# A change to a kernel

A Trainium2 kernel in raw Bass. Each change is traced through the code before it is run; then its result is given, and at the end why.

## The inputs

The reference program's inputs, by name, type and shape:

~~~text
x: float32 [6250, 128]
src: int32 [100000]
dst: int32 [100000]
edge_attr_128: float32 [100000, 128]
edge_type_8: int32 [100000]
L0_gnn_W: float32 [128, 128]
L0_gnn_b: float32 [128]
L0_gnn_We: float32 [128, 128]
L0_gnn_be: float32 [128]
L1_gnn_q_w: float32 [128, 128]
L1_gnn_q_b: float32 [128]
L1_gnn_k_w: float32 [128, 128]
L1_gnn_v_w: float32 [128, 128]
L1_gnn_out_w: float32 [128, 128]
L1_gnn_out_b: float32 [128]
L1_gnn_g1: float32 [128]
L1_gnn_b1: float32 [128]
L1_gnn_lin1_w: float32 [512, 128]
L1_gnn_lin1_b: float32 [512]
L1_gnn_lin2_w: float32 [128, 512]
L1_gnn_lin2_b: float32 [128]
L1_gnn_g2: float32 [128]
L1_gnn_b2: float32 [128]
L2_gnn_W1: float32 [8, 128, 256]
L2_gnn_root1: float32 [128, 256]
L2_gnn_b1: float32 [256]
L2_gnn_W2: float32 [8, 256, 128]
L2_gnn_root2: float32 [256, 128]
L2_gnn_b2: float32 [128]
L3_gnn_Wq: float32 [128, 128]
L3_gnn_bq: float32 [128]
L3_gnn_Wk: float32 [128, 128]
L3_gnn_bk: float32 [128]
L3_gnn_Wv: float32 [128, 128]
L3_gnn_bv: float32 [128]
L3_gnn_Wskip: float32 [128, 128]
L3_gnn_bskip: float32 [128]
L3_gnn_Wgate: float32 [256, 128]
L3_gnn_Wfuse: float32 [128, 128]
~~~

## The kernel

This version passes the check below. Parts that the changes do not touch are left out, as marked.

~~~python
from contextlib import ExitStack
import concourse.bass as bass
from concourse import mybir
P = 128
D = 128
N = 6250
E = 100000
NW = 50
NP = NW * P
REST = N - (N // P) * P
LASTW = N // P
T = 832
TB = 7
TA = TB * P
EP, EC = 125, E // 125
RELS = 8
HS = 8
S = 16
NS = T // S
HID = 256
# ... lines 21 to 50 left out
def windows_of(nc, g, engine, first, count=4, at=TA, top=NW - 1):
    _, values = nc.values_load_multi_w_load_instructions(
        g.rows[0:1, bass.ds(first + at, count)], engines=(engine,), min_val=0, max_val=top,
        skip_runtime_bounds_check_because="tile_tables clamps every entry to this range")
    return values
def window_of(nc, g, engine, k):
    _, values = nc.values_load_multi_w_load_instructions(
        g.rows[0:1, bass.ds(k + 2 * TA, 1)], engines=(engine,), min_val=0, max_val=NW - 1,
        skip_runtime_bounds_check_because="the survey ranks the windows 0 to NW - 1")
    return values[0]
# ... lines 61 to 71 left out
    def sb(self, name, shape, dt=F32):
        return self.ctx.enter_context(self.nc.sbuf_tensor(f"{self.name}_{name}", shape, dt))
    def ps(self, name, shape=(P, 512), dt=F32):
        return self.ctx.enter_context(self.nc.psum_tensor(f"{self.name}_{name}", list(shape), dt))
def survey(nc, g, sem, a):
# ... lines 77 to 79 left out
    with Stage(nc, "sv") as st:
# ... lines 81 to 83 left out
        dsti, part = st.sb("dsti", [EP, EC], I32), st.sb("part", [EP, EC], I32)
# ... lines 85 to 100 left out
        pf, ps = st.ps("pf"), st.ps("ps")
# ... lines 102 to 257 left out
def tables(nc, g, sem, a, early, scratch):
# ... lines 259 to 261 left out
    K = NW // 5
    EVEN, LAY = 24, 30
    with Stage(nc, "od") as od:
        si, part = g.sources, od.sb("part", [EP, EC], I32)
# ... lines 266 to 269 left out
    with Stage(nc, "tb") as st:
# ... lines 271 to 280 left out
        ps = st.ps("ps")
        pt = [st.ps("pt0"), st.ps("pt1")]
# ... lines 283 to 290 left out
        slot, turn_of = {}, {}
# ... lines 292 to 294 left out
        with nc.Block() as block:
# ... lines 296 to 371 left out
            def _(pe):
                for i in range(GR):
                    pe.wait_ge(built, 2 * (i + 1))
                    for k in range(W):
                        mm = nc.tensor.matmul(ps[:, 0:NW], low[:, i % 2, :, k], high[:, i % 2, :, k],
# ... lines 377 to 476 left out
def sort_edges(nc, g, sem, src, dst, etype, attr):
    LO, HI = P, NW
    S = 4
    with Stage(nc, "so") as st:
        pay = st.sb("pay", [EP, EC, 4], I32)
        flat = st.sb("flat", [EP, 3, EC], I32)
        part = st.sb("part", [EP, EC], I32)
        digit, mask, run, pos, ones = (st.sb(k, [EP, EC]) for k in ("digit", "mask", "run", "pos", "ones"))
        posi = st.sb("posi", [EP, EC], I32)
        count, total, base = (st.sb(k, [EP, P]) for k in ("count", "total", "base"))
        before = st.sb("before", [EP, EP])
        pay_s, idx_s = st.sb("pay_s", [EP, S, 4], I32), st.sb("idx_s", [EP, S], I32)
        frow = st.sb("frow", [EP, S, D])
        ps, pb = st.ps("ps"), st.ps("pb")
        pld, numbered, counted, mm, placed, staged, passed, out = (
# ... lines 492 to 618 left out
        self.pt, self.po = st.ps("pt"), st.ps("po")
# ... lines 620 to 695 left out
        self.nc.scalar.activation(self.h_of(k), self.x_of(v), ACT.Relu, bias=self.shift[:, :],
                                  scale=self.rstd[:, :]).then_inc(self.normed, 1)
# ... lines 698 to 723 left out
def gather_nodes(nc, g, sem, name, table, index, coef, weights, biases, scale, queries):
    R = 32
    G = 4
    B = 6
    V = 4
    with Stage(nc, name) as st:
        rows = st.sb("rows", [P, R, D])
        sel = st.sb("sel", [P, V, G, P])
        ps = [st.ps(f"ps{b}") for b in range(B)]
        nodes = Nodes(nc, g, sem, st, name, weights, biases, False, scale, queries)
        gathered = [sem(f"{name}_g{r}") for r in range(R // G)]
        sel_made, summed, added = sem(name + "_sel"), sem(name + "_summed"), sem(name + "_added")
        with nc.Block() as block:
# ... lines 737 to 783 left out
            def _(dve):
                windows = []
                def make_sel(n):
                    if n >= V:
                        dve.wait_ge(summed, G * (n - V + 1))
                    for s in range(G):
                        t = n * G + s
                        ins = nc.vector.tensor_scalar(sel[:, n % V, s, :], g.iota[:, :], g.dloc[:, t:t + 1],
                                                      coef[:, t:t + 1], ALU.is_equal, ALU.mult)
                    ins.then_inc(sel_made, 1)
                def add(t):
                    if t % S == 0:
                        windows[:] = windows_of(nc, g, mybir.EngineType.DVE, t, S)
                    x = nodes.x_of(windows[t % S])
                    if t % 2 == 0:
                        dve.wait_ge(summed, t + 2)
                    if t >= 1:
                        dve.wait_ge(added, t)
                    nc.vector.tensor_tensor(x, x, ps[t % B][:, 0:D], ALU.add).then_inc(added, 1)
# ... lines 803 to 821 left out
def gather_first(nc, g, sem, a, queries, own):
    R = 16
    G = 4
    B = 4
    H = 8
# ... lines 827 to 831 left out
    with Stage(nc, "l0e") as st:
        rows = st.sb("rows", [P, R, 2 * D])
        sel = st.sb("sel", [P, 2, G, P])
# ... lines 835 to 839 left out
        deg, both, part, more, has = (st.sb("deg", [P, 1]), st.sb("both", [P, 2]), st.sb("part", [P, 2]), st.sb("more", [P, 1]),
# ... lines 841 to 848 left out
        ps = [st.ps(f"ps{b}") for b in range(B)]
# ... lines 850 to 866 left out
        with nc.Block() as block:
# ... lines 868 to 1005 left out
            def _(pe):
# ... lines 1007 to 1050 left out
                for k in range(3):
                    mm = nc.tensor.transpose(pv[:, k * D:(k + 1) * D], wraw[:, k * D:(k + 1) * D], g.ident[:, :])
# ... lines 1053 to 1063 left out
            def _(dve):
                c = Chain(dve, dv)
                def add(t, s, w):
                    dve.wait_ge(summed, t + 1)
                    reach(dve, added, t)
                    one = acc[:, bass.ds(w * W0, W0)]
                    nc.vector.tensor_tensor(one, one, ps[s][:, 0:W0], ALU.add).then_inc(added, 1)
# ... lines 1071 to 1082 left out
                def group(t0):
                    ws = held["ws"]
                    for s in range(G):
                        add(t0 + s, s, ws[s])
                def count(k, v):
                    reach(dve, scaled0, 2 * k)
                    reach(dve, rooted0, k)
                    base = 5 * k
                    nc.vector.tensor_reduce(deg[:, :], acc[:, bass.ds(v * W0 + 2 * D, RELS)], X, ALU.add).then_inc(degreed_step, 1)
                    dve.wait_ge(degreed_step, base + 1)
                    nc.vector.tensor_scalar(both[:, 0:1], deg[:, :], 1.0, None, ALU.max).then_inc(degreed_step, 1)
                    nc.vector.tensor_scalar(both[:, 1:2], deg[:, :], 1.0, None, ALU.add).then_inc(degreed_step, 1)
                    nc.vector.tensor_scalar(has[:, :], deg[:, :], 0.0, None, ALU.is_gt).then_inc(degreed_step, 1)
                    dve.wait_ge(degreed_step, base + 4)
                    nc.vector.reciprocal(part[:, :], both[:, :]).then_inc(degreed_step, 1)
                    dve.wait_ge(degreed_step, base + 5)
                    nc.vector.tensor_scalar(more[:, :], part[:, 1:2], 1.0, None, ALU.add).then_inc(degreed, 1)
# ... lines 1100 to 1209 left out
class Outputs:
    H = 2
# ... lines 1212 to 1250 left out
    def fetch(self, sp, j):
# ... lines 1252 to 1258 left out
        for i in range(2):
            at = self.window_rank(sp, i)
            sp.dma_start(self.pairs[j % 2][:, i, :, :].rearrange("p k f -> p (k f)"),
                         self.g.late_d[:, bass.ds(at * 2 * D, 2 * D)]).then_inc(self.landed[j % 2], 16)
# ... lines 1263 to 1267 left out
    def store(self, sp, k):
        if k == 0:
            sp.wait_ge(self.clamped, 1)
        if k < NW:
            v = windows_of(self.nc, self.g, mybir.EngineType.SP, k + P // 2, count=1, at=2 * TA, top=LASTW - 1)[0]
            sp.wait_ge(self.done, k + 1)
            sp.dma_start(self.out[bass.ds(v * P, P), :], self.res[:, k % 2, :]).then_inc(self.sent[k % 2], 16)
# ... lines 1275 to 1279 left out
        rows = min(P, N - v * P)
        sp.wait_ge(self.done, k + 1)
        sp.dma_start(self.out[v * P:v * P + rows, :], self.res[0:rows, k % 2, :]).then_inc(self.sent[k % 2], 16)
# ... lines 1283 to 1285 left out
    def share(self, act, k):
# ... lines 1287 to 1291 left out
        for h in range(self.H):
            at = h * (D // self.H)
            act.nop(nofuse=True)
            ins = nc.scalar.activation(self.z[:, at:at + D // self.H], self.acc[:, self.part(v, at, D // self.H)],
                                       ACT.Copy, scale=self.den[:, h:h + 1])
        ins.then_inc(self.evened, 1)
    def part(self, v, at, n):
        return bass.ds(v * self.AW + at, n) if not isinstance(v, int) else slice(v * self.AW + at, v * self.AW + at + n)
    def move(self, act, k):
# ... lines 1301 to 1303 left out
        self.nc.scalar.copy(self.ht[:, :], self.po[:, 0:D]).then_inc(self.moved, 1)
# ... lines 1305 to 1307 left out
    def squash(self, act, k):
        act.wait_ge(self.gated, k + 1)
        if k >= 1:
            act.wait_ge(self.weighed, k)
# ... lines 1312 to 1318 left out
    def mix(self, pe, k):
        pe.wait_ge(self.moved, k + 1)
# ... lines 1321 to 1349 left out
    def weigh(self, dve, k):
        dve.wait_ge(self.apart, k + 1)
        if k >= 1:
            dve.wait_ge(self.done, k)
        self.nc.vector.scalar_tensor_tensor(self.diff[:, 1, :], self.gates[:, 0, :], 1.0, self.diff[:, 0, :],
                                            ALU.add, ALU.mult).then_inc(self.weighed, 1)
    def finish(self, dve, k):
        dve.wait_ge(self.weighed, k + 1)
# ... lines 1358 to 1362 left out
def attention_edges(nc, g, sem, name, heads, queries, first, acc, aw, outputs=None):
    HD = D // heads
    G = 4
    GS = S // G
    R = 48
    RG = R // G
    V = 4
    own = 2 * heads if first else heads
    late = outputs is not None
    LAG = 7
    TB3 = 512 // aw
    NB = 2 if late else 3
    with Stage(nc, name) as st:
        o = outputs(st) if late else None
        rows = g.xh[:, 0:R * 2 * D].rearrange("p (r f) -> p r f", f=2 * D)
# ... lines 1378 to 1380 left out
        sel = st.sb("sel", [P, V, G, P])
# ... lines 1382 to 1388 left out
        both = st.sb("both", [P, 2 * P])
# ... lines 1390 to 1406 left out
        ps = [st.ps(f"ps{b}") for b in range(NB)]
        pw = [st.ps(f"pw{b}") for b in range(2)]
        px = [pw[b][:, 0:2 * P].rearrange("p (k s h) -> p k s h", k=2, h=HS) for b in range(2)]
# ... lines 1410 to 1419 left out
        def slot(t):
            return ps[t // TB3 % NB][:, t % TB3 * aw:(t % TB3 + 1) * aw]
        with nc.Block() as block:
# ... lines 1423 to 1459 left out
            def _(pe):
                held = {}
                def look_up(n):
                    if n % GS == 0:
                        held["ws"] = windows_of(nc, g, mybir.EngineType.PE, n * G, S)
                    ws = held["ws"][n % GS * G:n % GS * G + G]
# ... lines 1466 to 1468 left out
                    for i in range(G):
                        mm = nc.tensor.matmul(pq[n % 2][:, i * D:(i + 1) * D], wide[:, n // GS % 2, n % GS * G + i, :],
                                              queries[:, bass.ds(ws[i] * D, D)], start=True, stop=True)
                    mm.then_inc(looked, 1)
# ... lines 1473 to 1490 left out
                def turn_weights(b):
# ... lines 1492 to 1494 left out
                    mm = nc.tensor.transpose(px[b % 2][:, 0, :, :].rearrange("p s h -> p (s h)"), ex[:, :], g.ident[:, :])
                    if first:
                        pe.wait_ge(firsts, b + 1)
                        mm = nc.tensor.transpose(px[b % 2][:, 1, :, :].rearrange("p s h -> p (s h)"), mf[:, :], g.ident[:, :])
                    mm.then_inc(ex_turned, 1)
# ... lines 1500 to 1507 left out
                def sum_up(t):
                    n = t // G
                    if t % G == 0:
                        pe.wait_ge(weighted, n + 1)
                        pe.wait_ge(beside, n + 1)
                        pe.wait_ge(sel_made, n + 1)
                    if t >= TB3 * NB and t % TB3 == 0:
                        pe.wait_ge(added, t - TB3 * (NB - 1))
                    nc.tensor.matmul(slot(t), sel[:, n % V, t % G, :], ve[:, n % V, t % G, :],
                                     start=True, stop=True).then_inc(summed, 1)
# ... lines 1518 to 1569 left out
            def _(act):
                def widen(s):
# ... lines 1572 to 1574 left out
                    nc.scalar.copy(wide[:, s % 2, :, :], selt[:, s % 2, :, :]).then_inc(widened, 1)
# ... lines 1576 to 1588 left out
                def take_weights(b):
# ... lines 1590 to 1594 left out
                    nc.scalar.copy(weights[:, b % 2, 0:kinds, :, :], px[b % 2][:, 0:kinds, :, :]).then_inc(taken, 1)
                def widen_choice(n):
                    act.wait_ge(chosen, n + 1)
                    if n >= V:
                        act.wait_ge(summed, G * (n - V + 1))
                    nc.scalar.copy(sel[:, n % V, :, :], narrow[:, n % 2, :, :].rearrange("p n t -> p t n")).then_inc(sel_made, 1)
                def put_beside(n):
                    b = n // GS
                    act.wait_ge(taken, b + 1)
                    if n >= V:
                        act.wait_ge(summed, G * (n - V + 1))
                    k = n % GS * G
                    if first:
                        ins = nc.scalar.copy(ve[:, n % V, :, D:].rearrange("p i (k h) -> p i k h", k=2),
                                             weights[:, b % 2, :, k:k + G, :].rearrange("p k i h -> p i k h"))
                    else:
                        ins = nc.scalar.copy(ve[:, n % V, :, D:], weights[:, b % 2, 0, k:k + G, 0:heads])
                    ins.then_inc(beside, 1)
# ... lines 1613 to 1646 left out
            def _(dve):
                windows = {}
                def make_selt(s):
                    dve.wait_ge(local_in[s % 2], 16 * (s // 2 + 1))
                    if s >= 2:
                        dve.wait_ge(widened, s - 1)
                    nc.vector.tensor_scalar(selt[:, s % 2, :, :].rearrange("p s e -> p (s e)"), local[:, s % 2, :],
                                            g.tile_f[:, 0:1], None, ALU.is_equal).then_inc(selt_made, 1)
                def choose(n):
                    if n >= 2:
                        dve.wait_ge(sel_made, n - 1)
                    nc.vector.tensor_tensor(narrow[:, n % 2, :, :],
                                            dloc16[:, n * G:(n + 1) * G].unsqueeze(1).broadcast_to([P, P, G]),
                                            numbers[:, :, :], ALU.is_equal).then_inc(chosen, 1)
                def product(n):
# ... lines 1662 to 1666 left out
                    nc.vector.tensor_tensor(prod[:, n % 2, :, :], pq[n % 2][:, :].rearrange("p (s f) -> p s f", f=D),
                                            rows[:, r:r + G, D:], ALU.mult).then_inc(used, 1)
# ... lines 1669 to 1748 left out
                def scale_lead(b):
                    ws = windows_of(nc, g, mybir.EngineType.DVE, b * S)
                    windows.update({b * S + i: ws[i] for i in range(G)})
                    dve.wait_ge(factored, b + 1)
                    if b >= 1:
                        dve.wait_ge(added, S * b)
                    part = acc[:, bass.ds(ws[0] * aw, D)].rearrange("p (h d) -> p h d", h=heads)
                    nc.vector.tensor_tensor(part, part, factor[:, 0:heads].unsqueeze(2).broadcast_to([P, heads, HD]),
                                            ALU.mult).then_inc(scaled, 1)
                    part = acc[:, bass.ds(ws[0] * aw + D, own)]
                    nc.vector.tensor_tensor(part, part, factor[:, 0:own], ALU.mult).then_inc(scaled, 1)
                def weigh(n):
                    k, r = n % GS * G, n % RG * G
                    dve.wait_ge(taken, n // GS + 1)
                    if n >= V:
                        dve.wait_ge(summed, G * (n - V + 1))
                    nc.vector.tensor_tensor(ve[:, n % V, :, 0:D].rearrange("p s (h d) -> p s h d", h=heads),
                                            rows[:, r:r + G, 0:D].rearrange("p s (h d) -> p s h d", h=heads),
                                            px[n // GS % 2][:, 0, k:k + G, 0:heads].unsqueeze(3).broadcast_to([P, G, heads, HD]),
                                            ALU.mult).then_inc(weighted, 1)
                def add(t):
                    if t not in windows:
                        ws = windows_of(nc, g, mybir.EngineType.DVE, t)
                        windows.update({t + i: ws[i] for i in range(G)})
                    w = windows.pop(t)
                    dve.wait_ge(summed, min(T, t // TB3 * TB3 + TB3))
                    if t % S == 0:
                        dve.wait_ge(scaled, 2 * (t // S) + 2)
                    if t >= 1:
                        dve.wait_ge(added, t)
                    part = acc[:, bass.ds(w * aw, aw)]
                    nc.vector.tensor_tensor(part, part, slot(t), ALU.add).then_inc(added, 1)
# ... lines 1781 to 1785 left out
                nc.vector.tensor_copy(numbers[:, :, :], g.iota[:, :].unsqueeze(2).broadcast_to([P, P, G])).then_inc(ready, 1)
                nc.vector.tensor_copy(dloc16[:, :], g.dloc[:, 0:T]).then_inc(ready, 1)
# ... lines 1788 to 1792 left out
                for s in range(NS + 3):
# ... lines 1794 to 1845 left out
                    if has_z:
                        add(S * z)
                        weigh(GS * z + 1)
# ... lines 1849 to 1851 left out
                    if has_k and k >= 1:
                        o.weigh(dve, k - 1)
# ... lines 1854 to 1870 left out
                    if has_z:
                        add(S * z + 5)
                        weigh(GS * z + 2)
# ... lines 1874 to 1881 left out
                    if has_z:
                        add(S * z + 7)
                        if z + 1 < NS:
                            choose(GS * z + 4)
                if late:
                    dve.wait_ge(added, T)
                    for k in range(NS + 2 - LAG, o.EACH):
                        if k >= NS + 3 - LAG:
# ... lines 1890 to 1892 left out
                        o.weigh(dve, k)
                        o.finish(dve, k)
def layer1(nc, g, sem, a, queries, own):
    H = 8
    AW = D + 2 * H
    K = FF // P
    G = 4
    NG = -(-NW // G)
    PARTS = [0, 4, 16, 28, 40, NW]
    CH = 400
    NCH = NP // CH
    RZ = 6
    with Stage(nc, "l1") as st:
        with Stage(nc, "l1acc") as sacc:
# ... lines 1907 to 1909 left out
            own3 = own[:, :].rearrange("p (w h) -> p w h", h=H)
            v3 = g.h.rearrange("p (w f) -> p w f", f=D)
            with Stage(nc, "l1d") as sd:
# ... lines 1913 to 1926 left out
                w_msg = queries[:, 2 * RELS * HID:3 * RELS * HID].rearrange("p (r f) -> p r f", f=HID)
                pt, po, pw = ps[0:2], ps[2:4], ps[4:7]
# ... lines 1929 to 1932 left out
                (dv, ready, expd, coefs, weighted, summed, wt, wc, turned, moved, mixed, taken, spread, rooted, scaled,
                 x1_ready, hidden, biased, leaked, fused, added) = (
                    sem("l1d_" + k) for k in (
                        "dv", "ready", "exp", "coefs", "weighted", "summed", "wt", "wc", "turned", "moved", "mixed",
                        "taken", "spread", "rooted", "scaled", "x1", "hidden", "biased", "leaked", "fused", "added"))
# ... lines 1938 to 1948 left out
                with nc.Block() as block:
# ... lines 1950 to 1977 left out
                    def _(act):
# ... lines 1979 to 1983 left out
                        nc.scalar.copy(ow[:, :], pw[0][:, 0:D]).then_inc(wc, 1)
                        for k in range(NG):
# ... lines 1986 to 1988 left out
                            nc.scalar.copy(zt[:, k % 2, 0:cols(k)[1]], pt[k % 2][:, 0:cols(k)[1]]).then_inc(moved, 1)
                        act.wait_ge(wt, 2)
                        nc.scalar.copy(w1[:, :, :].rearrange("p k f -> p (k f)"), pw[1][:, :]).then_inc(wc, 1)
                        act.wait_ge(wt, 3)
                        nc.scalar.copy(w2[:, :, :].rearrange("p k f -> p (k f)"), pw[2][:, :]).then_inc(wc, 1)
# ... lines 1994 to 2005 left out
                    def _(pe):
                        pe.wait_ge(ob_in, 32)
                        nc.tensor.transpose(pw[0][:, 0:D], oraw[:, :], g.ident[:, :]).then_inc(wt, 1)
                        def turn(k):
                            lo, hi = of_group(k)
                            pe.wait_ge(summed, k + 1)
                            if k >= 2:
                                pe.wait_ge(moved, k - 1)
                            for j in range(hi - lo):
                                mm = nc.tensor.transpose(pt[k % 2][:, j * D:(j + 1) * D], acc3[:, lo + j, 0:D], g.ident[:, :])
                            mm.then_inc(turned, 1)
                        def mix(k):
                            pe.wait_ge(moved, k + 1)
# ... lines 2019 to 2029 left out
                        for k in range(K):
                            mm = nc.tensor.transpose(pw[1][:, k * P:(k + 1) * P], w1r[:, k, :], g.ident[:, :])
                        mm.then_inc(wt, 1)
                        for k in range(K):
                            mm = nc.tensor.transpose(pw[2][:, k * P:(k + 1) * P], w2r[:, k * P:(k + 1) * P], g.ident[:, :])
                        mm.then_inc(wt, 1)
# ... lines 2036 to 2043 left out
                        def narrow(i):
                            if i >= 2:
                                pe.wait_ge(added, i - 1)
                            for k in range(K):
                                pe.wait_ge(leaked, i * K + k + 1)
                                mm = nc.tensor.matmul(pf[i % 2][:, 0:CH], w2[:, k, :], ff[:, (i * K + k) % (2 * K), :],
                                                      start=(k == 0), stop=(k == K - 1))
                            mm.then_inc(fused, 1)
                        pe.wait_ge(wc, 3)
                        pe.wait_ge(moved, NG)
# ... lines 2054 to 2060 left out
                    def _(dve):
                        c = Chain(dve, dv)
                        c.step(nc.vector.tensor_scalar(none[:, :], g.deg[:, :], 0.0, FAR, ALU.is_equal, ALU.mult))
# ... lines 2064 to 2081 left out
                        def add_own(k):
# ... lines 2083 to 2085 left out
                            nc.vector.tensor_tensor(acc3[:, lo:hi, 0:D], acc3[:, lo:hi, 0:D], v3[:, lo:hi, :],
                                                    ALU.add).then_inc(summed, 1)
# ... lines 2088 to 2092 left out
                        def count(part, k, lo, hi, sem_, need):
                            dve.wait_ge(sem_, need)
                            ins = nc.vector.bn_stats(part[:, k, :], yt[:, lo:min(hi, N)])
                            ins.then_inc(dv, 1)
                            c.n = c.n + 1
                        def spread_of(b, part):
                            dve.wait_ge(dv, c.n)
                            c.step(nc.vector.bn_aggr(norm[:, b, 0:2], part[:, :, :].rearrange("p k s -> p (k s)")))
# ... lines 2101 to 2110 left out
                        for k in range(NG + 3):
# ... lines 2112 to 2117 left out
                            if 0 <= k - 3 < NG:
                                count(part1, k - 3, (k - 3) * G * D, (k - 2) * G * D, taken, k - 2)
# ... lines 2120 to 2122 left out
                        def widen_in(i):
                            if i >= 3:
                                dve.wait_ge(added, i - 2)
# ... lines 2126 to 2133 left out
                        def add_in(i):
                            dve.wait_ge(fused, i + 1)
                            dve.wait_ge(x1_ready, i + 1)
                            nc.vector.scalar_tensor_tensor(yt[:, i * CH:(i + 1) * CH], pf[i % 2][:, 0:CH], vec[:, 2:3],
                                                           x1[:, i % 3, :], ALU.add, ALU.add).then_inc(added, 1)
                        widen_in(0)
                        for i in range(NCH + 2):
# ... lines 2141 to 2147 left out
                            if 0 <= i - 2 < NCH:
                                count(part2, i - 2, (i - 2) * CH, (i - 1) * CH, added, i - 1)
                        spread_of(1, part2)
                        scale_of(1, vec[:, 3:4], vec[:, 4:5])
                messages(nc, g, sem, queries[:, 0:2 * RELS * HID], w_msg, acc, yt, yc, norm, ps)
def messages(nc, g, sem, spare, w, rest, yt, yc, norm, ps):
    W = 4
    K = -(-NW // W)
    x3 = g.x[:, :].rearrange("p (w f) -> p w f", f=D)
    msg = spare.rearrange("p (b f) -> p b f", b=2)
# ... lines 2158 to 2160 left out
    pt, pm, pz = ps[0:2], ps[2:6], ps[6:8]
    (dv, laid, back, left, meaned, squared, evened, rooted, scaled, normed, turned, moved, mult, tk_a, tk_d) = (
        sem("l2a_" + k) for k in ("dv", "laid", "back", "left", "meaned", "squared", "evened", "rooted", "scaled", "normed",
                                  "turned", "moved", "mult", "tka", "tkd"))
# ... lines 2165 to 2167 left out
    with nc.Block() as block:
        @block.sync
        def _(sp):
            for v in range(NW):
                sp.wait_ge(tk_a, 2 * v + 2)
                sp.wait_ge(tk_d, 2 * v + 2)
                sp.dma_start(g.msg1_d[v * P:(v + 1) * P, :], msg[:, v % 2, :]).then_inc(stored[v % 2], 16)
# ... lines 2175 to 2177 left out
        def _(act):
# ... lines 2179 to 2198 left out
            def move(v):
# ... lines 2200 to 2202 left out
                nc.scalar.copy(ht[:, v % 2, :], pt[v % 2][:, 0:D]).then_inc(moved, 1)
# ... lines 2204 to 2214 left out
            for v in range(NW):
# ... lines 2216 to 2220 left out
                for b in range(2):
                    act.wait_ge(mult, 4 * v + b + 1)
                    nc.scalar.copy(msg[:, v % 2, b * 512:(b + 1) * 512], pm[b][:, :]).then_inc(tk_a, 1)
# ... lines 2224 to 2232 left out
        def _(pe):
            def turn_back(k):
# ... lines 2235 to 2238 left out
                for j in range(hi - lo):
                    mm = nc.tensor.transpose(pz[k % 2][:, j * D:(j + 1) * D], yc[:, k % 2, j * D:(j + 1) * D], g.ident[:, :])
                mm.then_inc(back, 1)
            def turn(v):
                pe.wait_ge(normed, v + 1)
                if v >= 2:
                    pe.wait_ge(moved, v - 1)
                nc.tensor.transpose(pt[v % 2][:, 0:D], g.h[:, v * D:(v + 1) * D], g.ident[:, :]).then_inc(turned, 1)
# ... lines 2247 to 2249 left out
            for v in range(NW):
# ... lines 2251 to 2253 left out
                pe.wait_ge(moved, v + 1)
# ... lines 2255 to 2262 left out
        def _(dve):
# ... lines 2264 to 2290 left out
            mean(2)
            for v in range(NW):
                k = v // W
                if v % W == 0 and k + 1 < K:
                    even(k + 1)
                if v >= 2:
                    dve.wait_ge(stored[v % 2], 16 * (v // 2))
                for b in range(2):
                    dve.wait_ge(mult, 4 * v + b + 3)
                    nc.vector.tensor_copy(msg[:, v % 2, (2 + b) * 512:(3 + b) * 512], pm[2 + b][:, :]).then_inc(tk_d, 1)
                if v % W == 0 and k + 1 < K:
                    scales(k + 1)
                if v % W == 3 and k + 3 < K:
# ... lines 2304 to 2321 stand in the diff
        pt, pm = st.ps("pt"), st.ps("pm")
        pr = pt[:, HID:HID + D]
        px = pt[:, HID + D:HID + 2 * D]
        w, root, bias = st.sb("w", [P, 2, RELS, D]), st.sb("root", [P, 2, D]), st.sb("bias", [P, D])
        hc, ht = st.sb("hc", [P, HID]), st.sb("ht", [P, 2, HID])
# ... lines 2327 to 2332 stand in the diff
            sem(f"{name}_{k}") for k in ("dv", "split", "selt", "counted", "marked", "weighed", "coef", "sel", "summed",
                                         "added"))
        ld, picked, turned, moved, rooted, mult, taken, biased, rtaken, own_out, own_turned, own_moved = (
# ... lines 2336 to 2347 stand in the diff
            def _(sp):
                def store(k):
                    v = window_of(nc, g, mybir.EngineType.SP, k)
                    sp.wait_ge(taken, 2 * k + 2)
                    sp.dma_start(g.msg2_d[bass.ds(v * P, P), :], msg[:, k % 2, :]).then_inc(stored[k % 2], 16)
                for s in range(NS):
                    if s >= 2:
                        sp.wait_ge(selt_made, s - 1)
                    sp.dma_start(local[:, s % 2, :], g.local_d[s * S * P:(s + 1) * S * P].partition_broadcast(P)) \
                        .then_inc(local_in[s % 2], 16)
                    if s == 1:
                        for k in range(2):
                            sp.dma_start(w[:, k, :, :], a["L2_gnn_W2"][:, k * P:(k + 1) * P, :].rearrange("r i o -> i r o")) \
# ... lines 2361 to 2365 left out
                            sp.dma_start(b_own[:, k:k + 1], a["L2_gnn_b1"][k * P:(k + 1) * P]
                                         .rearrange("(p o) -> p o", o=1)).then_inc(ld, 16)
                    if s >= LAG + 3:
                        store(s - LAG - 3)
                for k in range(NS - LAG - 3, NW):
                    store(k)
                for b in range(2):
                    sp.wait_ge(stored[b], 16 * (NW // 2))
            @block.scalar
            def _(act):
                for j in range(5):
                    part = acc[:, j * NW // 5 * width:(j + 1) * NW // 5 * width].rearrange("p (w f) -> p w f", f=P)
# ... lines 2378 to 2392 stand in the diff
                    if k >= 2:
                        act.wait_ge(mult, 2 * (k - 1))
                    for j in range(2):
                        nc.scalar.activation(ht[:, k % 2, j * P:(j + 1) * P], pt[:, j * P:(j + 1) * P], ACT.Relu,
                                             bias=b_own[:, j:j + 1]).then_inc(moved, 1)
                    if k >= 2:
                        act.wait_ge(stored[k % 2], 16 * (k // 2))
                    for b in range(2):
                        act.wait_ge(mult, 2 * k + b + 1)
                        nc.scalar.copy(msg[:, k % 2, b * 512:(b + 1) * 512], pm[:, :]).then_inc(taken, 1)
            @block.tensor
            def _(pe):
                def count(s, k0, k1):
                    pe.wait_ge(selt_made, s + 1)
                    if s >= 1 and k0 == 0:
                        pe.wait_ge(weighed, s)
                    for k in range(k0, k1):
                        if k % G == 0:
                            ws = windows_of(nc, g, mybir.EngineType.PE, s * S + k)
                        mm = nc.tensor.matmul(pn[:, k * K3:(k + 1) * K3], selt[:, s % 2, k, :],
                                              counts[:, bass.ds(ws[k % G] * K3, K3)], start=True, stop=True)
                    if k1 == S:
                        mm.then_inc(counted, 1)
# ... lines 2416 to 2427 stand in the diff
                        mm = nc.tensor.matmul(pt[:, j * P:(j + 1) * P], w_own[:, j * P:(j + 1) * P], xt[:, :],
                                              start=False, stop=True)
# ... lines 2430 to 2435 stand in the diff
                    mm.then_inc(rooted, 1)
                def multiply(k, b):
                    pe.wait_ge(taken, 2 * k + b)
                    for j in range(2):
                        mm = nc.tensor.matmul(pm[:, :], ht[:, k % 2, j * P:(j + 1) * P],
                                              w[:, j, 4 * b:4 * b + 4, :].rearrange("p r o -> p (r o)"),
                                              start=(j == 0), stop=(j == 1))
# ... lines 2443 to 2470 stand in the diff
                        turn_own(k)
                        turn(k)
                    multiply_root(k)
                    multiply(k, 0)
                    multiply(k, 1)
            @block.vector
            def _(dve):
                c = Chain(dve, dv)
                def make_selt(s):
                    dve.wait_ge(local_in[s % 2], 16 * (s // 2 + 1))
                    if s >= 2:
                        dve.wait_ge(counted, s - 1)
                    nc.vector.tensor_scalar(selt[:, s % 2, :, :].rearrange("p s e -> p (s e)"), local[:, s % 2, :],
                                            g.tile_f[:, 0:1], None, ALU.is_equal).then_inc(selt_made, 1)
                def mark(s):
                    if s >= 1:
                        dve.wait_ge(weighed, s)
                    nc.vector.tensor_tensor(of_rel[:, :, :],
                                            g.rel[:, s * S:(s + 1) * S].unsqueeze(2).broadcast_to([P, S, K3]),
                                            g.third[:, :, :].rearrange("p k r -> p (k r)").unsqueeze(1)
                                            .broadcast_to([P, S, K3]), ALU.is_equal).then_inc(marked, 1)
                def weigh(s):
                    dve.wait_ge(counted, s + 1)
                    dve.wait_ge(marked, s + 1)
                    if s >= 1:
                        dve.wait_ge(coef_made, s)
                    nc.vector.tensor_tensor(of_cnt[:, :, :], pn[:, 0:S * K3].rearrange("p (s r) -> p s r", s=S),
                                            of_rel[:, :, :], ALU.mult).then_inc(weighed, 1)
# ... lines 2499 to 2510 stand in the diff
                    nc.vector.tensor_tensor(xv, xv, bias[:, :], ALU.add).then_inc(biased, 1)
                    dve.wait_ge(rooted, k + 1)
                    dve.wait_ge(biased, k + 1)
                    nc.vector.tensor_tensor(xv, xv, pr, ALU.add).then_inc(rtaken, 1)
                c3 = counts[:, :].rearrange("p (w k r) -> p w k r", k=3, r=RELS)
                c.step(nc.vector.tensor_scalar(inv[:, :, :], g.count[:, :].rearrange("p (w f) -> p w f", f=RELS),
                                               1.0, None, ALU.max))
                c.step(nc.vector.reciprocal(inv[:, :, :], inv[:, :, :]))
                for k in range(3):
                    c.step(nc.vector.tensor_copy(c3[:, :, k, :], inv[:, :, :]))
                    if k < 2:
# ... lines 2522 to 2564 stand in the diff
        acc = st.sb("acc", [P, NW * HID])
        gather_relations(nc, g, sem, "l2e", g.msg1_d.rearrange("n (r f) -> (n r) f", r=RELS), g.msg_i, HID, acc, a)
def layer3(nc, g, sem, a, out):
    H = 2
    AW = D + H
    with Stage(nc, "l3") as st:
        acc = st.sb("acc", [P, NW * AW])
        with Stage(nc, "l3t") as tables:
            queries = tables.sb("queries", [P, NP])
            gather_nodes(nc, g, sem, "l2f", g.msg2_d.rearrange("n (r f) -> (n r) f", r=RELS), g.msg_i, g.coef,
                         [a["L3_gnn_Wv"], a["L3_gnn_Wk"], a["L3_gnn_Wq"]],
                         [a["L3_gnn_bv"], a["L3_gnn_bk"], a["L3_gnn_bq"]], 64.0 ** -0.5, queries)
            sem.give_back()
# ... lines 2578 to 2581 left out
def gnn_stack(nc, a, out):
    with ExitStack() as ctx:
        sem = Semaphores(nc)
        def sb(name, shape, dt=F32):
            return ctx.enter_context(nc.sbuf_tensor(name, shape, dt))
        g = Held()
        g.iota_i, g.tile_i = sb("iota_i", [P, P], I32), sb("tile_i", [P, TB], I32)
        g.iota, g.tile_f = sb("iota", [P, P]), sb("tile_f", [P, TB])
# ... lines 2590 to 2593 left out
        g.dloc, g.rel, g.coef = sb("dloc", [P, TA]), sb("rel", [P, TA]), sb("coef", [P, TA])
# ... lines 2595 to 2598 left out
        g.rows = sb("rows", [1, 2 * TA + P], I32)
        g.deg = sb("deg", [P, NW])
        g.count = sb("count", [P, NW * RELS])
        g.rows_d = nc.dram_tensor("rows_d", (1, 2 * TA + P), I32, kind="Internal").ap()
        g.keys_d = nc.dram_tensor("keys_d", (P + T * P + P,), F32, kind="Internal").ap()
# ... lines 2604 to 2607 left out
        g.local_d = nc.dram_tensor("local_d", (T * P,), BF16, kind="Internal").ap()
        g.mask_d = nc.dram_tensor("mask_d", (T * HS, 4 * P), BF16, kind="Internal").ap()
        g.ends_d = nc.dram_tensor("ends_d", (2, TA), F32, kind="Internal").ap()
        g.identb = sb("identb", [P, P], BF16)
        g.lead, g.rest = sb("lead", [P, NS]), sb("rest", [P, NS])
        g.by_head, g.of_head, g.by_tile = sb("by_head", [P, HS]), sb("of_head", [HS, P]), sb("by_tile", [P, S])
        g.third = sb("third", [P, 3, RELS])
# ... lines 2615 to 2617 left out
        g.msg1_d = nc.dram_tensor("msg1_d", (NP, RELS * HID), F32, kind="Internal").ap()
        g.msg2_d = nc.dram_tensor("msg2_d", (NP, RELS * D), F32, kind="Internal").ap()
# ... lines 2620 to 2625 left out
        queries, own = first.sb("queries", [P, NP]), first.sb("own", [P, NW * 8])
        with Stage(nc, "early") as early:
# ... lines 2628 to 2633 left out
            gather_first(nc, g, sem, a, queries, own)
# ... lines 2635 to 2637 left out
        layer1(nc, g, sem, a, queries, own)
# ... lines 2639 to 2644 left out
def kernel(**inputs):
# ... lines 2646 to 2655 left out
    out = nc.dram_tensor("out_0_dram", (N, D), F32, kind="ExternalOutput").ap()
# ... lines 2657 to 2659 left out
~~~

## The check

Each version is built for the chip and then run in the instruction-level simulator with its race detector on. The run must end, and the outputs must be finite and agree with the reference within bounds. A version can fail by a data race, a semaphore race, a deadlock, NaN or inf, wrong values, a read of memory that it has not written, or a refusal by the build. The simulator fills memory that was never written with NaN and refuses most reads of bytes that still belong to an earlier tile.

## Change 1, to the kernel above

~~~diff
--- before.py
+++ after.py
@@ -2304,18 +2304,20 @@
                     leave(k + 3)
                     mean(k + 3)
 def gather_relations(nc, g, sem, name, table, index, width, acc, a):
-    R = 16
+    R = 24
     G = 4
     B = 5
+    V = 4
+    AHEAD = V - 1
+    N = T // G
     LAG = 3
     K3 = 3 * RELS
     with Stage(nc, name) as st:
         rows = st.sb("rows", [P, R, width])
-        sel = st.sb("sel", [P, 2, G, P])
+        sel = st.sb("sel", [P, V, G, P])
         local = st.sb("local", [P, 2, S * P], BF16)
         selt = st.sb("selt", [P, 2, S, P], BF16)
         counts = st.sb("counts", [P, NW * K3], BF16)
-        inv = st.sb("inv", [P, NW, RELS])
         of_rel, of_cnt = st.sb("of_rel", [P, S, K3]), st.sb("of_cnt", [P, S, K3])
         ps = [st.ps(f"ps{b}") for b in range(B)]
         pn = st.ps("pn")
@@ -2327,6 +2329,7 @@
         w_own, b_own = st.sb("w_own", [P, HID]), st.sb("b_own", [P, 2])
         xc, xt = st.sb("xc", [P, D]), st.sb("xt", [P, D])
         msg = st.sb("msg", [P, 2, RELS * D])
+        inv = msg[:, 0, 0:NW * RELS].rearrange("p (w r) -> p w r", r=RELS)
         gathered = [sem(f"{name}_g{r}") for r in range(R)]
         local_in = [sem(f"{name}_local{b}") for b in range(2)]
         dv, split, selt_made, counted, marked, weighed, coef_made, sel_made, summed, added = (
@@ -2336,12 +2339,14 @@
             sem(f"{name}_{k}") for k in ("ld", "picked", "turned", "moved", "rooted", "mult", "taken", "biased", "rtaken",
                                          "own_out", "own_turned", "own_moved"))
         stored, zeroed = [sem(f"{name}_stored{b}") for b in range(2)], sem(f"{name}_zeroed")
+        def slot(t):
+            return ps[t // 2 % B][:, t % 2 * width:(t % 2 + 1) * width]
         with nc.Block() as block:
             @block.gpsimd
             def _(pool):
                 for t in range(MOST):
                     if t >= R and t % G == 0:
-                        pool.wait_ge(summed, t - R + G)
+                        pool.wait_ge(summed, (t - R + G) // 2)
                     pool.indirect_dma_start(rows[:, t % R, :], None, table,
                                             bass.IndirectOffsetOnAxis(index[:, t:t + 1], 0)).then_inc(gathered[t % R], 16)
             @block.sync
@@ -2378,15 +2383,19 @@
                     nc.scalar.activation(part, g.iota[:, :].unsqueeze(1).broadcast_to([P, NW // 5 * width // P, P]),
                                          ACT.Copy, scale=0.0).then_inc(zeroed, 1)
                 act.wait_ge(zeroed, 5)
+                own = window_of(nc, g, mybir.EngineType.Activation, 0)
+                nc.scalar.copy(xc[:, :], g.h[:, bass.ds(own * D, D)]).then_inc(own_out, 1)
                 for k in range(NW):
-                    v = window_of(nc, g, mybir.EngineType.Activation, k)
-                    nc.scalar.copy(xc[:, :], g.h[:, bass.ds(v * D, D)]).then_inc(own_out, 1)
+                    v = own
                     act.wait_ge(added, tiles_before(k))
                     if k >= 1:
                         act.wait_ge(turned, k)
                     nc.scalar.copy(hc[:, :], acc[:, bass.ds(v * HID, HID)]).then_inc(picked, 1)
                     act.wait_ge(own_turned, k + 1)
                     nc.scalar.copy(xt[:, :], px).then_inc(own_moved, 1)
+                    if k + 1 < NW:
+                        own = window_of(nc, g, mybir.EngineType.Activation, k + 1)
+                        nc.scalar.copy(xc[:, :], g.h[:, bass.ds(own * D, D)]).then_inc(own_out, 1)
                     act.wait_ge(turned, k + 1)
                     if k == 0:
                         act.wait_ge(ld, 128)
@@ -2416,12 +2425,13 @@
                 def turn_own(k):
                     pe.wait_ge(own_out, k + 1)
                     if k >= 1:
-                        pe.wait_ge(moved, 2 * k)
-                        pe.wait_ge(rtaken, k)
+                        pe.wait_ge(own_moved, k)
                     nc.tensor.transpose(px, xc[:, :], g.ident[:, :]).then_inc(own_turned, 1)
                 def turn(k):
                     pe.wait_ge(picked, k + 1)
                     pe.wait_ge(own_moved, k + 1)
+                    if k >= 1:
+                        pe.wait_ge(moved, 2 * k)
                     for j in range(2):
                         nc.tensor.matmul(pt[:, j * P:(j + 1) * P], hc[:, j * P:(j + 1) * P], g.ident[:, :],
                                          start=True, stop=False)
@@ -2430,6 +2440,8 @@
                     mm.then_inc(turned, 1)
                 def multiply_root(k):
                     pe.wait_ge(moved, 2 * k + 2)
+                    if k >= 1:
+                        pe.wait_ge(rtaken, k)
                     for j in range(2):
                         mm = nc.tensor.matmul(pr, ht[:, k % 2, j * P:(j + 1) * P], root[:, j, :],
                                               start=(j == 0), stop=(j == 1))
@@ -2443,28 +2455,30 @@
                     mm.then_inc(mult, 1)
                 pe.wait_ge(split, 1)
                 count(0, 0, S)
+                count(1, 0, S)
                 for t in range(T):
                     s, k = t // S, t % S
                     if t % G == 0:
                         pe.wait_ge(sel_made, t // G + 1)
-                    if t >= B:
-                        pe.wait_ge(added, t - B + 1)
+                    if t % 2 == 0 and t >= 2 * B:
+                        pe.wait_ge(added, t - 2 * B + 2)
                     if t < MOST:
                         pe.wait_ge(gathered[t % R], 16 * (t // R + 1))
-                    nc.tensor.matmul(ps[t % B][:, 0:width], sel[:, t // G % 2, t % G, :], rows[:, t % R, :],
-                                     start=True, stop=True).then_inc(summed, 1)
-                    if s + 1 < NS and k in (7, 11):
-                        count(s + 1, 0 if k == 7 else 8, 8 if k == 7 else S)
-                    if s >= LAG and k == 8:
+                    mm = nc.tensor.matmul(slot(t), sel[:, t // G % V, t % G, :], rows[:, t % R, :], start=True, stop=True)
+                    if t % 2 == 1:
+                        mm.then_inc(summed, 1)
+                    if s + 2 < NS and k in (11, 15):
+                        count(s + 2, 0 if k == 11 else 8, 8 if k == 11 else S)
+                    if s >= LAG and k == 0:
                         if s == LAG:
                             pe.wait_ge(ld, 128)
                         turn_own(s - LAG)
                     if s >= LAG and k == 12:
                         turn(s - LAG)
-                    if s >= LAG + 1 and k == 2:
+                    if s >= LAG + 1 and k == 8:
                         multiply_root(s - LAG - 1)
                         multiply(s - LAG - 1, 0)
-                    if s >= LAG + 1 and k == 5:
+                    if s >= LAG + 1 and k == 14:
                         multiply(s - LAG - 1, 1)
                 for k in range(NS - LAG - 1, NW):
                     if k >= NS - LAG:
@@ -2499,12 +2513,24 @@
                 def make_coef(s):
                     dve.wait_ge(weighed, s + 1)
                     nc.vector.tensor_reduce(g.coef[:, s * S:(s + 1) * S], of_cnt[:, :, :], X, ALU.add).then_inc(coef_made, 1)
+                def make_sel(n, j):
+                    if j == 0:
+                        if n >= V:
+                            dve.wait_ge(summed, G // 2 * (n - V + 1))
+                        if n % (S // G) == 0:
+                            dve.wait_ge(coef_made, n // (S // G) + 1)
+                    t = n * G + j
+                    ins = nc.vector.tensor_scalar(sel[:, n % V, j, :], g.iota[:, :], g.dloc[:, t:t + 1],
+                                                  g.coef[:, t:t + 1], ALU.is_equal, ALU.mult)
+                    if j == G - 1:
+                        ins.then_inc(sel_made, 1)
                 def add(t, w):
-                    dve.wait_ge(summed, t + 1)
+                    if t % 2 == 0:
+                        dve.wait_ge(summed, t // 2 + 1)
                     if t >= 1:
                         dve.wait_ge(added, t)
                     part = acc[:, bass.ds(w * width, width)]
-                    nc.vector.tensor_tensor(part, part, ps[t % B][:, 0:width], ALU.add).then_inc(added, 1)
+                    nc.vector.tensor_tensor(part, part, slot(t), ALU.add).then_inc(added, 1)
                 def add_root(k):
                     v = window_of(nc, g, mybir.EngineType.DVE, k)
                     xv = g.x[:, bass.ds(v * D, D)]
@@ -2522,43 +2548,35 @@
                         c.step(nc.vector.tensor_tensor(inv[:, :, :], inv[:, :, :], c3[:, :, k, :], ALU.subtract))
                 nc.vector.engine_nop().then_inc(split, 1)
                 make_selt(0)
-                mark(0)
-                weigh(0)
-                make_coef(0)
-                for n in range(T // G):
+                make_selt(1)
+                for s in range(2):
+                    mark(s)
+                    weigh(s)
+                    make_coef(s)
+                mark(2)
+                for n in range(AHEAD):
+                    for j in range(G):
+                        make_sel(n, j)
+                dve.wait_ge(zeroed, 5)
+                for n in range(N):
                     s, q = n // (S // G), n % (S // G)
-                    if n == 1:
-                        dve.wait_ge(zeroed, 5)
-                    if n >= 1:
-                        ws = windows_of(nc, g, mybir.EngineType.DVE, (n - 1) * G)
-                    if n >= 2:
-                        dve.wait_ge(summed, (n - 1) * G)
-                    if q == 0:
-                        dve.wait_ge(coef_made, s + 1)
+                    ws = windows_of(nc, g, mybir.EngineType.DVE, n * G)
+                    if q == 0 and s >= 1 and s + 1 < NS:
+                        weigh(s + 1)
+                        make_coef(s + 1)
                     for j in range(G):
-                        t = n * G + j
-                        ins = nc.vector.tensor_scalar(sel[:, n % 2, j, :], g.iota[:, :], g.dloc[:, t:t + 1],
-                                                      g.coef[:, t:t + 1], ALU.is_equal, ALU.mult)
-                        if j == G - 1:
-                            ins.then_inc(sel_made, 1)
-                        if n >= 1:
-                            add(t - G, ws[j])
-                    if s + 1 < NS:
-                        if q == 0:
-                            make_selt(s + 1)
-                        elif q == 1:
-                            mark(s + 1)
-                        elif q == 3:
-                            weigh(s + 1)
-                            make_coef(s + 1)
-                    if s > LAG and q == 2:
-                        if s == LAG + 1:
+                        if n + AHEAD < N:
+                            make_sel(n + AHEAD, j)
+                        add(n * G + j, ws[j])
+                    if q == 1 and s + 2 < NS:
+                        make_selt(s + 2)
+                    if q == 2 and s >= 1 and s + 2 < NS:
+                        mark(s + 2)
+                    if s > LAG + 1 and q == 0:
+                        if s == LAG + 2:
                             dve.wait_ge(ld, 128)
-                        add_root(s - LAG - 1)
-                ws = windows_of(nc, g, mybir.EngineType.DVE, T - G)
-                for j in range(G):
-                    add(T - G + j, ws[j])
-                for k in range(NS - LAG - 1, NW):
+                        add_root(s - LAG - 2)
+                for k in range(NS - LAG - 2, NW):
                     add_root(k)
 def layer2(nc, g, sem, a):
     with Stage(nc, "l2") as st:
~~~

### Trace

1. Hunks in order.
 - Constants: R 16→24, V=4, AHEAD=3, N=208. `sel` grows to four groups, and the SBUF tensor `inv` goes.
 - `inv` becomes a view of `msg[:, 0, 0:400]`.
 - `slot(t)` puts two 256-wide tiles in each of the five `ps` banks. The pool wait on `summed` is halved.
 - ACT: the copy into `xc` (`own_out`) moves ahead of the wait on `turned`.
 - PE: `turn_own` waits only on `own_moved`. `turn` gains the `moved` wait and `multiply_root` gains `rtaken`.
 - PE loop: `count` runs two ahead, at 11 and 15. `turn_own` goes from 8 to 0, `multiply_root` and `multiply(.,0)` from 2 to 8, and `multiply(.,1)` from 5 to 14. `turn` stays at 12.
 - DVE: new `make_sel`, `add` waits by pairs, the loop is reordered, and `add_root` lags one more.

2. Does the `ps` ring hold? A tile is 256 fp32, so a 2 KiB bank holds two. `summed` rises once per odd t, and `add(0)` waits `summed >= 1`, so both tiles of bank 0 are finished before DVE reads it. At t=10 PE reuses bank 0 and waits `added >= 10-10+2 = 2`, so tiles 0 and 1 have been read. At t=830 it waits 822, which covers tiles 820 and 821 of the same bank (415%5=0, 410%5=0). The ring is exclusive by bank.

3. Rows ring: at t=24 the pool waits `summed >= (24-24+4)//2 = 2`, meaning tiles 0 to 3 are multiplied, and it then overwrites slots 0 to 3. Correct. `gathered[t % R]` has 24 semaphores by the same R.

4. `sel` ring: `make_sel(4,0)` waits `summed >= 2*(4-4+1) = 2`, so tiles 0 to 3 are done with slot 0. It runs in DVE trip n=1. PE at t=16 needs `sel_made >= 5`, which comes from that trip. The last trip with work is n=204, which makes group 207.

5. `inv` inside `msg`: 50*8 = 400 columns of 1024 fit. DVE writes and reads it before `split`, and ACT writes `msg[:,0]` only after `mult >= 1`, which PE reaches after `pe.wait_ge(split, 1)`. The chain from `split` orders the two, to the extent that it already orders `counts`.

6. Start-up of the counts. DVE makes selt 0 and 1, then marks 0 and waits `counted >= 1`. PE does `count(0)`, then `count(1)` waits `weighed >= 1`, which `weigh(0)` gives, and `weigh(1)` waits `counted >= 2`. It proceeds. `count(2)` at t=11 needs `selt_made >= 3`, made at n=1 after adds to tile 7, all of whose matmuls precede t=11. `weigh(2)` at n=4 needs `counted >= 3`, incremented at t=15. PE reaches t=15 with `sel_made` 4, from trip n=0. `make_sel(8)` at n=5 needs `coef_made >= 3`, given at n=4. No cycle.

7. The window pipeline moved, so it needs a walk by hand. PE with LAG=3:
 - s=3, tile 0: `turn_own(0)` waits `own_out >= 1`, given before the ACT loop.
 - s=3, tile 12: `turn(0)` waits `picked >= 1` and `own_moved >= 1`, then gives `turned` = 1.
 - s=4, tile 0: `turn_own(1)` waits `own_out >= 2` and `own_moved >= 1`.
 - s=4, tile 8: `multiply_root(0)` waits `moved >= 2`. Then `multiply(0,0)` gives `mult` = 1.
 - s=4, tile 12: `turn(1)` waits `picked >= 2`, `own_moved >= 2`, `moved >= 2`.
 - s=4, tile 14: `multiply(0,1)` would give `mult` = 2.

8. ACT, trip k=0: `picked` = 1, `xt` copied (`own_moved` = 1), `xc` for window 1 copied (`own_out` = 2), wait `turned >= 1`, two Relus (`moved` = 2). Then `act.wait_ge(mult, 2 * k + b + 1)` with b=0 needs 1, satisfied by tile 8, and `taken` = 1. With b=1 it needs `mult >= 2`. Only after that does trip k=1 run the copy into `hc` that makes `picked` = 2.

9. Can `mult` reach 2 before PE needs `picked >= 2`? The only printed increment is at the end of `multiply`, one per call. `multiply_root` increments `rooted`. Before s=4 tile 12 exactly one `multiply` has been issued. The PE stream holds `pe.wait_ge(picked, k + 1)` of `turn(1)` at tile 12, ahead of tile 14. PE waits for ACT's second `picked`, ACT waits for PE's second `mult`, and each increment lies behind the other's wait. Before the change the second multiply stood at tile 5, ahead of `turn` at 12. This is a closed cycle on every schedule, at t = 4*16+12 = 76.

10. Does the hoisted ACT block help? It hoists only `own_out`. `picked` and the next `own_moved` are still after both `taken` copies, so the cycle stands.

11. The `pt` bank: `pt[:,0:256]`, `pr` and `px` share one bank. `turn_own(1)` writes `px` at s=4 tile 0, and its waits `own_out >= 2` and `own_moved >= 1` are both met before ACT's Relus of window 0 read `pt[:,0:256]`. The old `moved` wait ordered them and is gone. The Trainium skill's PSUM page states that a TensorE write and a ScalarE read in one bank and quadrant collide even at disjoint columns. Tiles 13 to 15 lie between, so the Relus may well have ended by then in time, but nothing orders them. Later, `turn_own` and `turn` could also meet DVE's read of `pr` in `add_root`, but the run stops before that.

12. Remaining order: `add_root(0)` would run at s=5, q=0, and PE never gets that far. The SP store of window 0 waits `taken >= 2`, also never met.

13. Weighing: the cycle between PE at tile 76 (`picked >= 2`) and ACT (`mult >= 2`) is met on every schedule. The unordered use of the `pt` bank by `turn_own(1)` comes slightly earlier, but it touches disjoint columns and needs overlap in time or a detector that judges by bank order. The certain fault ranks first, so the forecast is a deadlock in the first `gather_relations` window hand-over, with the bank race as the alternative.

Verdict before the run: it deadlocks (chance of passing: 2 in 100).

### Result

The version failed with a data race.

~~~text
PsumBankConflict: PSUM bank conflict (core 0): PE WRITE(l2e_pt) and the earlier Activation READ(l2e_pt) both use PSUM bank 6, partitions 0-31, and nothing orders them: the earlier instruction is Activation instruction #1978 and engine PE is only synchronized with Activation instructions through #1976.
Prior Instruction I-81568 : ACT Activation out=[dt.float32@l2e_ht_set+128:[[512, 128], [1, 128]]] in=[dt.float32@l2e_pt_set+128:[[512, 128], [1, 128]], dt.float32@l2e_b_own_set+1:[[2, 128], [1, 1]], 1, 0] func=ActivationFunctionType.Relu  update:S[l2e_moved]++1
Current Instruction I-84219 :  PE Matmult wait:S[l2e_own_moved]>=1 out=[dt.float32@l2e_pt_set+384:[[512, 128], [1, 128]]] in=[dt.float32@ident_set:[[128, 128], [1, 128]], dt.float32@l2e_xc_set:[[128, 128], [1, 128]]] start_tensor_calc=True stop_tensor_calc=True is_transpose=True tile_size=(128, 128) tile_position=(0, 0)  update:S[l2e_own_turned]++1
~~~

## Trying a fix

Step 11 found it: `turn_own(1)` (I-84219) writes `px` knowing Activation through #1976, while #1978 is window 0's second Relu. The bank needs `moved` and `rtaken` before `turn_own`, hence root, `add_root`, then `turn_own`; step 9's cycle needs both multiplies before `turn`.

~~~diff
--- before.py
+++ after.py
@@ -2426,5 +2426,6 @@
                     pe.wait_ge(own_out, k + 1)
                     if k >= 1:
-                        pe.wait_ge(own_moved, k)
+                        pe.wait_ge(moved, 2 * k)
+                        pe.wait_ge(rtaken, k)
                     nc.tensor.transpose(px, xc[:, :], g.ident[:, :]).then_inc(own_turned, 1)
                 def turn(k):
@@ -2470,5 +2471,5 @@
                     if s + 2 < NS and k in (11, 15):
                         count(s + 2, 0 if k == 11 else 8, 8 if k == 11 else S)
-                    if s >= LAG and k == 0:
+                    if s >= LAG and k == 8:
                         if s == LAG:
                             pe.wait_ge(ld, 128)
@@ -2476,8 +2477,8 @@
                     if s >= LAG and k == 12:
                         turn(s - LAG)
-                    if s >= LAG + 1 and k == 8:
+                    if s >= LAG + 1 and k == 2:
                         multiply_root(s - LAG - 1)
                         multiply(s - LAG - 1, 0)
-                    if s >= LAG + 1 and k == 14:
+                    if s >= LAG + 1 and k == 5:
                         multiply(s - LAG - 1, 1)
                 for k in range(NS - LAG - 1, NW):
@@ -2573,9 +2574,9 @@
                     if q == 2 and s >= 1 and s + 2 < NS:
                         mark(s + 2)
-                    if s > LAG + 1 and q == 0:
-                        if s == LAG + 2:
+                    if s > LAG and q == 0:
+                        if s == LAG + 1:
                             dve.wait_ge(ld, 128)
-                        add_root(s - LAG - 2)
-                for k in range(NS - LAG - 2, NW):
+                        add_root(s - LAG - 1)
+                for k in range(NS - LAG - 1, NW):
                     add_root(k)
 def layer2(nc, g, sem, a):
~~~

The `pt` bank becomes a serial chain: transpose, `xt` copy, `turn`, Relus, root product, `add_root`, next transpose. In stage s, tile 2 gives `rooted`, DVE reads `pr` after adding tiles 0 to 3, and tile 8 can pass `rtaken`; `mult` is complete at tile 5, before `turn` at 12. The remaining risk is `tiles_before`, which is left out, or a hidden fault in the paired slots or rings. A pass is likely. Chance of passing: 83 in 100.

The patched version passed the check.

The pass confirms that the patched version has neither the bank conflict nor a deadlock; it was not run on a chip. The patch cures the fault: `moved` and `rtaken` are real edges ahead of the `px` write. The later `moved` wait in `turn` and `rtaken` wait in `multiply_root` are now redundant. It gives up the new PE positions 0, 8 and 14 and the longer `add_root` lag. No run tested the four hunks singly.

## Why change 1 failed

The Trainium skill's PSUM page decides the case: accesses by two engines collide by bank and quadrant, whatever the columns. Before the change, `pe.wait_ge(moved, 2 * k)` and `pe.wait_ge(rtaken, k)` in `turn_own` kept PE off the ACT and DVE reads of `pt`. A chip is exposed too: overlapping accesses raise `PSUM_COLLISION`, and colliding reads mostly return wrong data. Whether these two overlap in time on a chip was not measured.

The trace in hindsight. Step 13 went wrong. Step 11 had found the exact pair, but step 13 set it below the deadlock because it "touches disjoint columns and needs overlap in time or a detector that judges by bank order". The check names a race detector, and the edge is missing on every schedule. Tile 64 precedes tile 76 in the PE stream, so the race was both certain and first.

Step 1 is wrong in a detail: `turn_own` does not wait only on `own_moved`, since `pe.wait_ge(own_out, k + 1)` stays in it, as step 11 counts.

The cycle of steps 8 to 10 holds by the code, though the failing run stopped before it: `turn(1)` at tile 76 waits `picked >= 2`, while `multiply(0, 1)` stands at tile 78. The patched version lacks it, with the second multiply at k == 5 and `turn` at k == 12.

To carry over. When a wait moves to a later place in an engine's stream, list every other engine's access to the PSUM banks and quadrants that the instructions now ahead of the wait touch, and check each for a remaining order, whatever the columns. Under a race detector, rank a missing edge by where its second access stands in the stream, not by likely timing.
